# A change to a kernel

A Trainium2 kernel in raw Bass. Each change is traced through the code before it is run; then its result is given, and at the end why.

## The inputs

From the reference program:

~~~python
kernel_name = 'mk_conv_seq_d4_conv_nhwc768_r4_a6371a'
~~~

The reference program's inputs, by name, type and shape:

~~~text
x: float32 [4, 16, 16, 192]
L0_conv_norm1_g: float32 [192]
L0_conv_norm1_b: float32 [192]
L0_conv_qkv_w: float32 [192, 576]
L0_conv_qkv_b: float32 [576]
L0_conv_proj_w: float32 [192, 192]
L0_conv_proj_b: float32 [192]
L0_conv_rel_pos_h: float32 [27, 16]
L0_conv_rel_pos_w: float32 [27, 16]
L0_conv_norm2_g: float32 [192]
L0_conv_norm2_b: float32 [192]
L0_conv_mlp_w1: float32 [192, 768]
L0_conv_mlp_b1: float32 [768]
L0_conv_mlp_w2: float32 [768, 192]
L0_conv_mlp_b2: float32 [192]
L1_conv_wq: float32 [192, 576]
L1_conv_bq: float32 [576]
L1_conv_wk: float32 [192, 576]
L1_conv_bk: float32 [576]
L1_conv_wv: float32 [192, 576]
L1_conv_bv: float32 [576]
L1_conv_rel_pos_0: float32 [31, 48]
L1_conv_rel_pos_1: float32 [31, 48]
L1_conv_wo: float32 [576, 192]
L1_conv_bo: float32 [192]
L1_conv_ln1_scale: float32 [192]
L1_conv_ln1_offset: float32 [192]
L1_conv_ln2_scale: float32 [192]
L1_conv_ln2_offset: float32 [192]
L1_conv_w1: float32 [192, 768]
L1_conv_b1: float32 [768]
L1_conv_w2: float32 [768, 192]
L1_conv_b2: float32 [192]
L2_conv_g1: float32 [192]
L2_conv_beta1: float32 [192]
L2_conv_w_qkv: float32 [192, 576]
L2_conv_b_qkv: float32 [576]
L2_conv_w_proj: float32 [192, 192]
L2_conv_b_proj: float32 [192]
L2_conv_rel_pos_h: float32 [27, 16]
L2_conv_rel_pos_w: float32 [27, 16]
L2_conv_g2: float32 [192]
L2_conv_beta2: float32 [192]
L2_conv_w_fc1: float32 [192, 768]
L2_conv_b_fc1: float32 [768]
L2_conv_w_fc2: float32 [768, 192]
L2_conv_b_fc2: float32 [192]
L3_conv_w1: float32 [2, 8, 24, 24]
L3_conv_b1: float32 [2, 8, 24]
L3_conv_w2: float32 [2, 8, 24, 24]
L3_conv_b2: float32 [2, 8, 24]
~~~

## The kernel

This version passes the check below. Parts that the changes do not touch are left out, as marked.

~~~python
from contextlib import ExitStack
import numpy as np
import concourse.bass as bass
from concourse import mybir
F32 = mybir.dt.float32
F32R = mybir.dt.float32r
ALU = mybir.AluOpType
ACT = mybir.ActivationFunctionType
AX = mybir.AxisListType
NB, IMG, C = 4, 16, 192
TOK = IMG * IMG
NT = NB * TOK
TILES = NT // 128
CK = C // 2
HEADS, HALF = 12, 6
FF = 4 * C
FM = FF // 128
BIG = 1e30
EDGE = 14
STRIP_A = NB * IMG * 2
STRIP_B = NB * 2 * EDGE
NE = STRIP_A + STRIP_B
FREQ = IMG // 2 + 1
MODES = IMG * FREQ
MT = MODES // 2
NBLK, BS = 8, C // 8
SHRINK = 0.01
class Layer:
    def __init__(self, index, head_dim, window, eps, gelu):
        self.index, self.hd, self.win, self.eps, self.gelu = index, head_dim, window, eps, gelu
        self.split = head_dim == 16
        self.pads = IMG % window != 0
        self.dim = HEADS * head_dim
        self.scale = head_dim ** -0.5
        self.per_chunk = CK // head_dim
        self.chunks = HEADS // self.per_chunk
        self.bufs = 1 if self.split else 2
        self.slot = 32 if head_dim == 16 else 64
        self.vcol = 32 if head_dim == 16 else 52
        self.per_group = 128 // self.slot
# ... lines 41 to 45 left out
        self.pc = self.npad // 2
# ... lines 47 to 50 left out
        self.rows = self.max_row + parts
        self.aug_dmas = 5 if self.split else 3
        self.units = 5 if self.pads else 4
LAYERS = [Layer(0, 16, 14, 1e-5, ACT.Gelu), Layer(1, 48, 16, 1e-5, ACT.Gelu_apprx_tanh),
          Layer(2, 16, 14, 1e-6, ACT.Gelu)]
def key_constants(L):
    w, parts = L.win, 2 if L.split else 1
    n = TOK + L.pad_cols
    hot = np.zeros((w, parts, 2, n), np.float32)
    masks = np.zeros((5 if L.pads else 0, n), np.float32)
    ones = np.ones((parts, n), np.float32)
    for kh in range(IMG):
        for kw in range(IMG):
            j = kh * IMG + kw
            hot[w - 1 - kh % w, :, 0, j] = 1
            hot[w - 1 - kw % w, :, 1, j] = 1
            if L.pads:
                masks[kh // w, j] = 1
                masks[2 + kw // w, j] = 1
    for p in range(L.npad):
        kh, kw = divmod(p, w)
        j = TOK + p
        hot[w - 1 - kh, :, 0, j] = 1
        hot[w - 1 - kw, :, 1, j] = 1
        real_h, real_w = kh < IMG - w, kw < IMG - w
        if real_h and real_w:
            masks[0, j] = masks[1, j] = 1
        elif real_h:
            masks[3, j] = 1
        elif real_w:
            masks[1, j] = 1
        else:
            masks[4, j] = 1
    return np.ascontiguousarray(np.concatenate([hot.reshape(-1, n), masks, ones]))
def query_masks():
    m = np.zeros((5, IMG, IMG), np.float32)
    low = np.arange(IMG) < EDGE
    m[0, ~low, :] = -BIG
    m[1, low, :] = -BIG
    m[2, :, ~low] = -BIG
    m[3, :, low] = -BIG
    m[4, :EDGE, :EDGE] = -BIG
    return m.reshape(5, TOK)
def fourier():
    pos = np.arange(IMG)
    h, w, kh, kw = np.meshgrid(pos, pos, pos, np.arange(FREQ), indexing="ij")
    ang = 2 * np.pi * ((h * kh + w * kw) % IMG) / IMG
    cos, sin = np.cos(ang).reshape(TOK, MODES) / IMG, np.sin(ang).reshape(TOK, MODES) / IMG
    weight = np.tile(np.where((np.arange(FREQ) == 0) | (np.arange(FREQ) == FREQ - 1), 1.0, 2.0), IMG)
    fwd = np.concatenate([cos, -sin], 1)
    inv = np.stack([(cos * weight).T, (-sin * weight).T])
    fwd = fwd.reshape(2, 128, 2 * MODES).transpose(1, 0, 2)
    inv = inv.reshape(2, 2, MT, TOK).transpose(2, 1, 0, 3)
    return np.ascontiguousarray(fwd, np.float32), np.ascontiguousarray(inv, np.float32)
class Count:
    def __init__(self, nc, ctx, name, per_layer, step=1):
        self.sem = ctx.enter_context(nc.semaphore(name))
        self.base = [sum(per_layer[:i]) for i in range(len(per_layer) + 1)]
        self.step = step
    def at(self, layer, i):
        return self.sem, self.step * (self.base[layer] + i + 1)
RING = 6
MAX_BANK, SCORE_BANK, TR_BANK, O_BANK = (0, 1), (2, 3, 4), 5, (6, 7)
def attention_steps(L):
    n = L.index
    out = []
    def chunk_units(c):
        return [(kind, c, u) for kind in ("q", "k", "rh", "rw") for u in range(2)]
    if n == 0:
        out += [("ln", 0, 0, 0), ("ln", 0, 1, 2)]
    out += [("v", t, 0, 4 + 2 * (t % 2)) for t in range(TILES)]
    upfront = 1 if L.split else 2
    bank = 0
    for c in range(upfront):
        for unit in chunk_units(c):
            out.append((*unit, bank))
            bank = (bank + 1) % 6
        out += [("aug", h, 0, 0) for h in range(c * L.per_chunk, (c + 1) * L.per_chunk)]
    out += [("max", 0, 0, 0), ("maxT", 0, 0, 0), ("max", 1, 0, 0)]
    first = {0: 1, 1: 0, 2: 1}[n]
    later = [unit for c in range(upfront, L.chunks) for unit in chunk_units(c)]
    per_head = 3 if L.split else 4
    pending, ready, scored = None, upfront * L.per_chunk, 0
    waiting = list(range(ready, HEADS))
    def lay_out_heads():
        while waiting and waiting[0] < ready and waiting[0] - RING < scored:
            out.append(("aug", waiting.pop(0), 0, 0))
    for h in range(HEADS):
        quota = [per_head if h >= first else 0]
        def unit():
            nonlocal ready
            if later and quota[0]:
                quota[0] -= 1
                u = later.pop(0)
                out.append((*u, TR_BANK))
                if u[0] == "rw" and u[2] == 1:
                    ready = (u[1] + 1) * L.per_chunk
                    lay_out_heads()
        if h + 1 < HEADS:
            out.append(("maxT", h + 1, 0, 0))
        unit()
        out.append(("scores", h, 0, 0))
        scored = h + 1
        lay_out_heads()
        if pending is not None:
            out += [("norm", pending, 0, 0), ("norm", pending, 1, 0)]
            pending = None
        unit()
        if h + 2 < HEADS:
            out.append(("max", h + 2, 0, 0))
        unit()
        if h % 2:
            out.append(("pv", h - 1, 0, 0))
            unit()
        if (h + 1) % L.per_group == 0:
            out.append(("copy_o", h // L.per_group, 0, 0))
            pending = h // L.per_group
        unit() if h % 2 == 0 else None
    assert not later
    out += [("norm", pending, 0, 0), ("norm", pending, 1, 0)]
    out += [("proj", t, 0, t % 4) for t in range(4)] + [("ln", 1, 0, 4)]
    out += [("proj", t, 0, t % 4) for t in range(4, TILES)] + [("ln", 1, 1, 6)]
    out += [("up", m, 0, m % 4) for m in range(FM)]
    out += [("down", t, 0, 4 + t % 4) for t in range(4)]
    out += [("up", m, 1, (m + 2) % 4) for m in range(FM)]
    if n + 1 < len(LAYERS):
        out.append(("next_ln", 0, 0, 0))
    out += [("down", t, 0, 4 + t % 4) for t in range(4, TILES)]
    if n + 1 < len(LAYERS):
        out.append(("next_ln", 0, 1, 2))
    return out
def all_steps():
    for L in LAYERS:
        for step, i, u, bank in attention_steps(L):
            if step == "next_ln":
                yield LAYERS[L.index + 1], "ln", i, u, bank
            else:
                yield L, step, i, u, bank
def build(nc, io, out):
    with ExitStack() as ctx:
        _build(nc, ctx, io, out)
def _build(nc, ctx, io, out):
    def sb(where, name, shape, dt=F32):
        return where.enter_context(nc.sbuf_tensor(name, shape, dt))
    def count(name, per_layer, step=1):
        return Count(nc, ctx, name, per_layer, step)
    X = sb(ctx, "X", [128, TILES, C])
    XN = sb(ctx, "XN", [128, TILES, C])
    XT = sb(ctx, "XT", [CK, 2, NT])
    IDN = sb(ctx, "IDN", [128, 128])
    SEL = {s: sb(ctx, f"SEL{s}", [128, 128]) for s in (32, 64)}
    STAT = sb(ctx, "STAT", [128, TILES, 6])
    MV = sb(ctx, "MV", [128, TILES, 2])
    STD = sb(ctx, "STD", [128, TILES])
    RSTD = sb(ctx, "RSTD", [128, TILES])
    EPS = sb(ctx, "EPS", [128, 2])
    WQKV = sb(ctx, "WQKV", [CK, 2, 3 * max(L.dim for L in LAYERS)])
    COL = [sb(ctx, f"COL{L.index}", [128, 8 + 2 * L.chunks + FM]) for L in LAYERS]
    SKB = [sb(ctx, f"SKB{L.index}", [CK, L.chunks]) for L in LAYERS]
    VB = [sb(ctx, f"VB{L.index}", [128, L.dim]) for L in LAYERS]
    B2 = [sb(ctx, f"B2_{L.index}", [128, C]) for L in LAYERS]
    RB = [sb(ctx, f"RB{L.index}", [CK, 2, L.rel, L.per_chunk]) for L in LAYERS]
    PS = ctx.enter_context(nc.psum_tensor("PS", [128, 8, 512], F32))
    mem = []
    for L in LAYERS:
# ... lines 216 to 223 left out
        rw = L.per_chunk * L.win
# ... lines 225 to 235 left out
            m["PP"] = sb(attn, f"PP{n}", [L.pc, 2, 2, NE])
# ... lines 237 to 245 left out
        m["PT"] = sb(attn, f"PT{n}", [128, 2, 2, NT])
# ... lines 247 to 254 left out
    spectral.enter_context(nc.sbuf_tensor("under_mlp", [128, 11000], F32))
    FW = sb(spectral, "FW", [128, 2, 2 * MODES])
    GI = sb(spectral, "GI", [MT, 2, 2, TOK])
    WS = sb(spectral, "WS", [CK, 2, 2, 2, CK])
# ... lines 259 to 262 left out
    XF = sb(spectral, "XF", [CK, 2, 2, NB * MODES])
    O1 = sb(spectral, "O1", [CK, 2, 2, NB * MODES])
    O2 = sb(spectral, "O2", [MT, 2, NB, 2, 2, CK])
    SH = sb(spectral, "SH", [MT, 2, 2, 2 * C])
    Y = sb(spectral, "Y", [128, TILES, C])
    spectral.close()
    def per(f):
        return [f(L) for L in LAYERS] + [0]
    dve_step = ctx.enter_context(nc.semaphore("dve_step"))
    x_in = count("x_in", [1, 0, 0, 0], 16)
    const_in = count("const_in", [4 + 4 * 3, 0, 0, 0], 16)
    wqkv_in = count("wqkv_in", [1, 1, 1, 0], 16)
    wp_in = count("wp_in", [1, 1, 1, 0], 16)
    mlp_in = count("mlp_in", [2, 2, 2, 0], 16)
# ... lines 277 to 282 left out
    pad_values = count("pad_values", per(lambda L: 1 if L.pads else 0))
    pad_keys = count("pad_keys", per(lambda L: L.chunks if L.pads else 0))
    skb_done = count("skb_done", [1, 1, 1, 0])
# ... lines 286 to 289 left out
    xt_done = count("xt_done", [8, 8, 8, 0])
    v_psum = count("v_psum", [TILES] * 3 + [0])
    v_done = count("v_done", [TILES] * 3 + [0])
    two = per(lambda L: 2 * L.chunks)
    two_split = per(lambda L: 2 * L.chunks if L.split else 0)
    psum_of = {kind: count(kind + "_psum", two) for kind in ("q", "k", "rh", "rw")}
# ... lines 296 to 298 left out
    split_hi, split_lo = count("split_hi", two_split), count("split_lo", two_split)
# ... lines 300 to 306 left out
                  for p in (0, 1)]
    scores_psum = count("scores_psum", per(lambda L: HEADS * L.units))
    probs_done = count("probs_done", per(lambda L: HEADS * L.units))
    pv_done = count("pv_done", [HEADS // 2] * 3 + [0])
    o_copied = count("o_copied", per(lambda L: 2 * L.groups))
    sums_psum = count("sums_psum", per(lambda L: 2 * L.groups))
    sums_inv = count("sums_inv", per(lambda L: 2 * L.groups))
# ... lines 314 to 330 left out
    def aug_at(L, h):
        return aug_in[h % RING].at(L.index, (h // RING + 1) * L.aug_dmas - 1)
    def max_row_at(L, h):
        k = 2 if L.split else 1
        return max_row_in[h % 2].at(L.index, (h // 2 + 1) * k - 1)
    def chunk_read(L, c):
        return [aug_at(L, h) for h in range(c * L.per_chunk, (c + 1) * L.per_chunk)]
    def values(L, t, h):
        return mem[L.index]["V"][:, t, h * L.vcol:h * L.vcol + L.slot]
    def image(ap):
        return ap.rearrange("r (b y x) -> r b y x", b=NB, y=IMG)
    def rel_views(L, m, step, c, u, bank, low):
        rows = L.per_chunk * L.win
        tile = m["REL"][c % L.bufs][:, 2 * low + (step == "rw"), :]
        part = slice(8 * u, 8 * u + 8)
        if step == "rh":
            return image(tile)[:, :, part, :], PS[0:rows, bank, :].rearrange("r (y b x) -> r b y x", b=NB, y=8)
        return image(tile)[:, :, :, part], PS[0:rows, bank, :].rearrange("r (x b y) -> r b y x", b=NB, x=8)
    def raw(ap):
        return ap.bitcast(F32) if ap.dtype == F32R else ap
    block = ctx.enter_context(nc.Block())
    @block.sync
    def _(sp):
        sp.dma_start(X[:, :, :], io["x"].rearrange("(t p) c -> p t c", p=128)).then_inc(x_in.sem, 16)
        for dst, src in ((IDN[:, :], io["idn"]), (EPS[:, :], io["eps"]), (SEL[32][:, :], io["sel32"]),
                         (SEL[64][:, :], io["sel64"])):
            sp.dma_start(dst, src).then_inc(const_in.sem, 16)
        for L in LAYERS:
            n = L.index
            for dst, src in ((COL[n][:, :], io[f"col{n}"]), (VB[n][:, :], io[f"vb{n}"].partition_broadcast(128)),
                             (B2[n][:, :], io[f"b2_{n}"].partition_broadcast(128)),
                             (RB[n][:, :, :, :], io[f"rb{n}"])):
                sp.dma_start(dst, src).then_inc(const_in.sem, 16)
        def load_wqkv(n):
            sp.dma_start(WQKV[:, :, 0:3 * LAYERS[n].dim], io[f"wqkv{n}"]).then_inc(wqkv_in.sem, 16)
        def load_attention(L):
            n, m = L.index, mem[L.index]
            rows = L.rows - L.rel_row
            if L.split:
                sp.dma_start(m["KC32"][:, :], io[f"kc{n}"]).then_inc(masks_in.sem, 16)
                sp.dma_start(m["QM32"][:, :], io["qm"]).then_inc(masks_in.sem, 16)
            if n:
                sp.wait_ge(*x_end.at(n - 1, TILES - 1))
            sp.dma_start(m["WP"][:, :, :], io[f"wp{n}"]).then_inc(wp_in.sem, 16)
            if L.split:
                sp.wait_ge(*masks_cast.at(n, 1))
            for s in range(RING):
                kdst = raw(m["KA"][L.rel_row:L.rows, s, :])
                ksrc = raw(m["KC"][:, :]) if L.split else io[f"kc{n}"]
                sp.dma_start(kdst[:, 0:NT].rearrange("r (b t) -> r b t", b=NB),
                             ksrc[:, 0:TOK].unsqueeze(1).broadcast_to([rows, NB, TOK])).then_inc(aug_const.sem, 16)
                if L.split:
                    sp.dma_start(kdst[:, NT:], ksrc[:, TOK:]).then_inc(aug_const.sem, 16)
                    sp.dma_start(raw(m["QA"][L.mask_row:L.max_row, s, :]).rearrange("r (b t) -> r b t", b=NB),
                                 raw(m["QM"][:, :]).unsqueeze(1).broadcast_to([5, NB, TOK]))\
                        .then_inc(aug_const.sem, 16)
        load_wqkv(0)
        load_attention(LAYERS[0])
        for L, step, h, u, bank in all_steps():
            n, m = L.index, mem[L.index]
            if step == "aug":
# ... lines 392 to 420 left out
                for r, part in enumerate((m["NRH"], m["NRL"]) if L.split else (m["NR"],)):
                    sp.dma_start(raw(m["QA"][L.max_row + r:L.max_row + r + 1, s, :]), raw(part[:, p, :]))\
                        .then_inc(max_row_in[p].sem, 16)
            elif step == "scores" and h == HEADS - 1:
                sp.wait_ge(*scores_psum.at(n, L.units * HEADS - 1))
                sp.dma_start(m["W1"][:, :, :], io[f"w1_{n}"]).then_inc(mlp_in.sem, 16)
                sp.dma_start(m["W2"][:, :, :], io[f"w2_{n}"]).then_inc(mlp_in.sem, 16)
                if n + 1 < len(LAYERS):
# ... lines 429 to 446 left out
    def _(pool):
        def prepare(L):
# ... lines 449 to 456 left out
                ins = nc.gpsimd.memset(v[:, t, :, L.hd:L.hd + 1], 1.0)
            ins.then_inc(v_ones.sem, 1)
            if L.pads:
                pool.wait_ge(*const_in.at(0, 15))
                nc.gpsimd.memset(m["BV"][:, :, L.hd + 1:], 0.0)
                nc.gpsimd.memset(m["BV"][:, :, L.hd:L.hd + 1], 1.0)
                nc.gpsimd.tensor_copy(m["BV"][:, :, 0:L.hd],
# ... lines 464 to 470 left out
        for L, step, i, u, bank in all_steps():
# ... lines 472 to 507 left out
                .then_inc(s2_clamped.sem, 1)
    @block.scalar
    def _(act):
        act.wait_ge(*const_in.at(0, 15))
        for L, step, i, u, bank in all_steps():
            n, m = L.index, mem[L.index]
            if step == "ln":
# ... lines 515 to 523 left out
                                         scale=g[:, k:k + 1], bias=g[:, 2 + k:3 + k]).then_inc(xt_done.sem, 1)
            elif step in ("q", "k"):
                if i >= L.bufs and u == 0:
                    for wait in chunk_read(L, i - L.bufs):
                        act.wait_ge(*wait)
                act.wait_ge(*psum_of[step].at(n, 2 * i + u))
                dst = m[step][i % L.bufs][:, u * 512:(u + 1) * 512]
                if step == "q":
# ... lines 532 to 538 left out
            elif step == "rh" or (step == "rw" and L.split):
# ... lines 540 to 544 left out
                nc.scalar.activation(dst, src, ACT.Copy)\
                    .then_inc((rh_hi_done if step == "rh" else rw_hi_done).sem if L.split else rh_done.sem, 1)
            elif step == "scores":
                h = i
                if h >= 2:
                    act.wait_ge(*pv_done.at(n, h // 2 - 1))
                for k in range(L.units):
                    j = L.units * h + k
                    act.wait_ge(*scores_psum.at(n, j))
                    if k < 4:
                        dst, src = m["PT"][:, h % 2, k % 2, (k // 2) * 512:(k // 2 + 1) * 512], \
                            PS[:, SCORE_BANK[j % 3], :]
                    else:
                        dst, src = m["PP"][:, h % 2, :, :], PS[0:L.pc, SCORE_BANK[j % 3], 0:2 * NE]
                    nc.scalar.activation(dst, src, ACT.Exp).then_inc(probs_done.sem, 1)
            elif step == "copy_o":
                act.wait_ge(*pv_done.at(n, (i + 1) * L.per_group // 2 - 1))
                if i:
                    act.wait_ge(*o_done.at(n, 2 * i - 1))
                for k in range(2):
                    nc.scalar.activation(m["OS"][:, k, :], PS[:, O_BANK[k], :], ACT.Copy).then_inc(o_copied.sem, 1)
# ... lines 566 to 584 left out
    def _(dve):
        steps = [0]
        def link(ins):
            steps[0] += 1
            ins.then_inc(dve_step, 1)
            dve.wait_ge(dve_step, steps[0])
        dve.wait_ge(*x_in.at(0, 0))
        for L, step, i, u, bank in all_steps():
            n, m = L.index, mem[L.index]
            if step == "ln":
                s, tiles = i, range(4 * u, 4 * u + 4)
# ... lines 596 to 614 left out
            elif step == "v":
                t = i
                if t == 0:
                    dve.wait_ge(*const_in.at(0, 15))
                    dve.wait_ge(*v_ones.at(n, 0))
                    nc.vector.tensor_scalar(SKB[n][:, :], COL[n][0:CK, 8 + L.chunks:8 + 2 * L.chunks], L.scale,
                                            None, ALU.mult).then_inc(skb_done.sem, 1)
                dve.wait_ge(*v_psum.at(n, t))
                nh = HEADS if L.hd == 16 else HEADS // 2
                v = m["V"][:, t, 0:HEADS * L.vcol].rearrange("p (h d) -> p h d", h=HEADS)
                for g in range(HEADS // nh):
                    ins = nc.vector.tensor_tensor(
                        v[:, g * nh:(g + 1) * nh, 0:L.hd],
                        PS[:, bank + g, 0:nh * L.hd].rearrange("p (h d) -> p h d", h=nh),
                        VB[n][:, g * nh * L.hd:(g + 1) * nh * L.hd].rearrange("p (h d) -> p h d", h=nh), ALU.add)
                ins.then_inc(v_done.sem, 1)
            elif step == "k" and u == 0 and L.pads:
                if i:
                    for wait in chunk_read(L, i - 1):
                        dve.wait_ge(*wait)
                nc.vector.tensor_scalar(m["k"][0][:, NT:],
                                        COL[n][0:CK, 8 + L.chunks + i:9 + L.chunks + i].broadcast_to([CK, L.pad_cols]),
                                        L.scale, None, ALU.mult).then_inc(pad_keys.sem, 1)
# ... lines 638 to 649 left out
                nc.vector.tensor_copy(dst, src).then_inc(rw_done.sem, 1)
            elif step == "max":
                h = i
                if h >= 2:
                    dve.wait_ge(*maxT_psum.at(n, h - 2))
                for k in range(TILES):
                    j = TILES * h + k
                    dve.wait_ge(*max_psum.at(n, j))
                    nc.vector.tensor_reduce(m["NM"][:, h % 2, k:k + 1], PS[:, MAX_BANK[j % 2], 0:TOK + L.npad],
# ... lines 659 to 691 left out
        def shrink(u):
            b, mt = divmod(u, 2)
            dve.wait_ge(*s2_clamped.at(3, u))
            view = "p (c r k) -> p r c k"
            nc.vector.tensor_tensor(O2[:, mt, b, :, :, :], SH[:, 0, u % 2, :].rearrange(view, c=2, r=2),
                                    SH[:, 1, u % 2, :].rearrange(view, c=2, r=2), ALU.subtract)\
                .then_inc(s2_done.sem, 1)
# ... lines 699 to 712 left out
    def _(pe):
        free_by = {}
        def claim(bank, event):
            if bank in free_by:
                pe.wait_ge(*free_by[bank])
            free_by[bank] = event
        def mm(dst, lhsT, rhs, start, stop, loose=False):
            return nc.tensor.matmul(dst, lhsT, rhs, start=start, stop=stop, skip_group_check=loose)
        pe.wait_ge(*const_in.at(0, 15))
        for L, step, i, u, bank in all_steps():
            n, m, D = L.index, mem[L.index], L.dim
            if step == "ln":
# ... lines 725 to 731 left out
                    last.then_inc(xt_psum.sem, 1)
            elif step == "v":
                t = i
                if t == 0:
                    pe.wait_ge(*wqkv_in.at(n, 0))
                pe.wait_ge(*xt_done.at(n, 2 * (t // 4) + 1))
                wide = min(D, 288)
                for g in range(D // wide):
# ... lines 740 to 743 left out
                last.then_inc(v_psum.sem, 1)
            elif step in ("q", "k"):
                c, part = i, int(step == "k")
                claim(bank, (k_done if part else q_done).at(n, 2 * c + u))
                for k in range(2):
                    last = mm(PS[0:CK, bank, :], WQKV[:, k, part * D + c * CK:part * D + (c + 1) * CK],
                              XT[:, k, u * 512:(u + 1) * 512], k == 0, k == 1)
                last.then_inc(psum_of[step].sem, 1)
            elif step in ("rh", "rw"):
                c, axis = i, int(step == "rw")
                claim(bank, (rw_done if axis else rh_done).at(n, 2 * c + u))
                pe.wait_ge(*q_done.at(n, 2 * c + 1))
                rows = L.per_chunk * L.win
                qd = image(m["q"][c % L.bufs][:, :])
# ... lines 758 to 763 left out
            elif step == "max":
                h, s = i, i % RING
                pe.wait_ge(*aug_at(L, h))
                pe.wait_ge(*aug_const.at(n, const_rows[n] - 1))
                for k in range(TILES):
                    j, b = TILES * h + k, k // 2
                    claim(MAX_BANK[j % 2], max_done.at(n, j))
                    keys, wide = m["KA"][0:L.max_row, s, b * TOK:(b + 1) * TOK], TOK
# ... lines 772 to 781 left out
                nc.tensor.transpose(PS[0:TILES, TR_BANK, 0:128], m["NM"][:, h % 2, :], IDN[:, :])\
                    .then_inc(maxT_psum.sem, 1)
            elif step == "scores":
                h, s = i, i % RING
                pe.wait_ge(*max_row_at(L, h))
                for k in range(4):
                    j = L.units * h + k
                    claim(SCORE_BANK[j % 3], probs_done.at(n, j))
                    for b in (2 * (k // 2), 2 * (k // 2) + 1):
                        k0 = b * TOK + (k % 2) * 128
                        last = mm(PS[:, SCORE_BANK[j % 3], (b % 2) * TOK:(b % 2 + 1) * TOK],
                                  m["KA"][:, s, k0:k0 + 128], m["QA"][:, s, b * TOK:(b + 1) * TOK], True, True)
                    last.then_inc(scores_psum.sem, 1)
                if L.pads:
                    j = L.units * h + 4
                    claim(SCORE_BANK[j % 3], probs_done.at(n, j))
                    q = image(m["QA"][:, s, :])
                    for pc in range(2):
                        keys = m["KA"][:, s, NT + pc * L.pc:NT + (pc + 1) * L.pc]
                        dst = PS[0:L.pc, SCORE_BANK[j % 3], pc * NE:(pc + 1) * NE]
                        mm(dst[:, 0:STRIP_A], keys, q[:, :, :, EDGE:], True, True)
                        last = mm(dst[:, STRIP_A:], keys, q[:, :, EDGE:, 0:EDGE], True, True)
                    last.then_inc(scores_psum.sem, 1)
            elif step == "pv":
                pair = (i, i + 1)
                if i % L.per_group == 0:
                    for k in range(2):
                        claim(O_BANK[k], o_copied.at(n, 2 * (i // L.per_group) + k))
                pe.wait_ge(*probs_done.at(n, L.units * (i + 2) - 1))
                if L.pads and i == 0:
                    pe.wait_ge(*pad_values.at(n, 0))
                o = {(h, k): PS[h % L.per_group * L.slot:(h % L.per_group + 1) * L.slot, O_BANK[k], :]
                     for h in pair for k in range(2)}
                for b in range(NB):
                    for kc in range(2):
                        for h in pair:
                            last = mm(o[h, b // 2][:, (b % 2) * TOK:(b % 2 + 1) * TOK], values(L, 2 * b + kc, h),
                                      m["PT"][:, h % 2, kc, b * TOK:(b + 1) * TOK],
                                      b % 2 == 0 and kc == 0, kc == 1, True)
                if L.pads:
                    na, nb = STRIP_A // 2, STRIP_B // 2
                    for k in range(2):
                        for pc in range(2):
# ... lines 825 to 871 left out
        for bank in range(8):
# ... lines 873 to 906 left out
def _pack(inputs):
    def f(name):
        return np.asarray(inputs[name])
    def cols(v, parts):
        return v.reshape(-1, parts).T
    def rows(w, parts):
        return w.reshape(-1, parts, w.shape[-1]).transpose(1, 0, 2)
# ... lines 914 to 917 left out
    for L, (prefix, keys) in zip(LAYERS, names):
        n = L.index
        g1, o1, g2, o2, rh, rw, wp, bp, w1, b1, w2, b2 = (f(prefix + k) for k in keys.split())
# ... lines 921 to 925 left out
        col = np.zeros((128, 8 + 2 * L.chunks + FM), np.float32)
        at = 0
# ... lines 928 to 934 left out
        rb = np.zeros((L.per_chunk, L.hd, 2, L.rel, L.per_chunk), np.float32)
# ... lines 936 to 944 left out
    for slot, row in ((32, 16), (64, 48)):
        sel = np.zeros((128, 128), np.float32)
# ... lines 947 to 949 left out
    arrays["eps"] = np.tile(np.array([1e-5, 1e-6], np.float32), (128, 1))
    arrays["fwd"], arrays["inv"] = fourier()
    per = CK // BS
# ... lines 953 to 961 left out
def kernel(**inputs):
    import concourse.bacc as _bacc
    from concourse.bass_utils import run_bass_kernel_spmd as _run
    nc = _bacc.Bacc("TRN2", target_bir_lowering=False, num_devices=1)
    arrays = _pack(inputs)
    io = {k: nc.dram_tensor(f"in_{k}", v.shape, F32, kind="ExternalInput").ap() for k, v in arrays.items()}
    out = nc.dram_tensor("out_y", (NT, C), F32, kind="ExternalOutput").ap()
    build(nc, io, out)
    r = _run(nc, [{f"in_{k}": v for k, v in arrays.items()}], core_ids=[0])
    return r.results[0]["out_y"].reshape(NB, IMG, IMG, C)
~~~

## The check

Each version is built for the chip and then run in the instruction-level simulator with its race detector on. The run must end, and the outputs must be finite and agree with the reference within bounds. A version can fail by a data race, a semaphore race, a deadlock, NaN or inf, wrong values, a read of memory that it has not written, or a refusal by the build. The simulator fills memory that was never written with NaN and refuses most reads of bytes that still belong to an earlier tile.

## Change 1, to the kernel above

~~~diff
--- before.py
+++ after.py
@@ -51,6 +51,7 @@
         self.rows = self.max_row + parts
         self.aug_dmas = 5 if self.split else 3
         self.units = 5 if self.pads else 4
+        self.per_pair = 2 if self.split else 8
 LAYERS = [Layer(0, 16, 14, 1e-5, ACT.Gelu), Layer(1, 48, 16, 1e-5, ACT.Gelu_apprx_tanh),
           Layer(2, 16, 14, 1e-6, ACT.Gelu)]
 def key_constants(L):
@@ -111,63 +112,75 @@
         return self.sem, self.step * (self.base[layer] + i + 1)
 RING = 6
 MAX_BANK, SCORE_BANK, TR_BANK, O_BANK = (0, 1), (2, 3, 4), 5, (6, 7)
+def alternate(main, extra):
+    taken = 0
+    for i, step in enumerate(main):
+        yield step, False
+        while taken * len(main) < (i + 1) * len(extra):
+            yield extra[taken], True
+            taken += 1
+def spread(main, extra):
+    return [step for step, _ in alternate(main, extra)] if main else extra
 def attention_steps(L):
     n = L.index
     out = []
     def chunk_units(c):
         return [(kind, c, u) for kind in ("q", "k", "rh", "rw") for u in range(2)]
     if n == 0:
-        out += [("ln", 0, 0, 0), ("ln", 0, 1, 2)]
-    out += [("v", t, 0, 4 + 2 * (t % 2)) for t in range(TILES)]
+        out.append(("ln", 0, 0, 0))
     upfront = 1 if L.split else 2
+    early = [(kind, c, 0) for c in range(upfront) for kind in ("q", "k")]
+    out += [(*unit, 4 + k) for k, unit in enumerate(early)]
+    out.append(("ln", 0, 1, 2))
     bank = 0
     for c in range(upfront):
         for unit in chunk_units(c):
-            out.append((*unit, bank))
-            bank = (bank + 1) % 6
+            if unit not in early:
+                out.append((*unit, bank))
+                bank = (bank + 1) % 4
         out += [("aug", h, 0, 0) for h in range(c * L.per_chunk, (c + 1) * L.per_chunk)]
-    out += [("max", 0, 0, 0), ("maxT", 0, 0, 0), ("max", 1, 0, 0)]
-    first = {0: 1, 1: 0, 2: 1}[n]
-    later = [unit for c in range(upfront, L.chunks) for unit in chunk_units(c)]
-    per_head = 3 if L.split else 4
-    pending, ready, scored = None, upfront * L.per_chunk, 0
-    waiting = list(range(ready, HEADS))
+    out += [("v", t, 0, 4 + 2 * (t % 2)) for t in range(TILES)]
+    units = [unit for c in range(upfront, L.chunks) for unit in chunk_units(c)]
+    if L.split:
+        out += [(*units.pop(0), k) for k in range(4)]
+    for h in range(2):
+        out += [("max", h, k, 0) for k in range(4)] + [("maxT", h, 0, 0)]
+    waiting = list(range(upfront * L.per_chunk, HEADS))
+    ready, scored = upfront * L.per_chunk, 0
     def lay_out_heads():
         while waiting and waiting[0] < ready and waiting[0] - RING < scored:
             out.append(("aug", waiting.pop(0), 0, 0))
-    for h in range(HEADS):
-        quota = [per_head if h >= first else 0]
-        def unit():
-            nonlocal ready
-            if later and quota[0]:
-                quota[0] -= 1
-                u = later.pop(0)
-                out.append((*u, TR_BANK))
-                if u[0] == "rw" and u[2] == 1:
-                    ready = (u[1] + 1) * L.per_chunk
+    finished = []
+    for h in range(0, HEADS, 2):
+        main = [("scores", a, k, 0) for a in (h, h + 1) for k in range(L.units)]
+        main += [("pv", h, k, 0) for k in range(L.units if L.pads else NB)]
+        maxima = []
+        if h + 2 < HEADS:
+            for a in (h + 2, h + 3):
+                maxima += [("max", a, k, 0) for k in range(4)] + [("maxT", a, 0, 0)]
+        mine, units = units[:L.per_pair], units[L.per_pair:]
+        extra = [(*unit, TR_BANK) for unit in mine]
+        for k, norm in enumerate(finished):
+            extra.insert(min(1 + 3 * k, len(extra)), norm)
+        finished = []
+        fill = spread(maxima, extra)
+        for step, filled in alternate(main, fill):
+            if not filled:
+                out.append(step)
+                if step[0] == "scores" and step[2] == L.units - 1:
+                    scored = step[1] + 1
                     lay_out_heads()
-        if h + 1 < HEADS:
-            out.append(("maxT", h + 1, 0, 0))
-        unit()
-        out.append(("scores", h, 0, 0))
-        scored = h + 1
-        lay_out_heads()
-        if pending is not None:
-            out += [("norm", pending, 0, 0), ("norm", pending, 1, 0)]
-            pending = None
-        unit()
-        if h + 2 < HEADS:
-            out.append(("max", h + 2, 0, 0))
-        unit()
-        if h % 2:
-            out.append(("pv", h - 1, 0, 0))
-            unit()
-        if (h + 1) % L.per_group == 0:
-            out.append(("copy_o", h // L.per_group, 0, 0))
-            pending = h // L.per_group
-        unit() if h % 2 == 0 else None
-    assert not later
-    out += [("norm", pending, 0, 0), ("norm", pending, 1, 0)]
+            else:
+                out.append(step)
+                if step[0] == "rw" and step[2] == 1:
+                    ready = (step[1] + 1) * L.per_chunk
+                    lay_out_heads()
+        if (h + 2) % L.per_group == 0:
+            g = h // L.per_group
+            out.append(("copy_o", g, 0, 0))
+            finished = [("norm", g, 0, 0), ("norm", g, 1, 0)]
+    out += finished
+    assert not units and not waiting
     out += [("proj", t, 0, t % 4) for t in range(4)] + [("ln", 1, 0, 4)]
     out += [("proj", t, 0, t % 4) for t in range(4, TILES)] + [("ln", 1, 1, 6)]
     out += [("up", m, 0, m % 4) for m in range(FM)]
@@ -176,8 +189,6 @@
     if n + 1 < len(LAYERS):
         out.append(("next_ln", 0, 0, 0))
     out += [("down", t, 0, 4 + t % 4) for t in range(4, TILES)]
-    if n + 1 < len(LAYERS):
-        out.append(("next_ln", 0, 1, 2))
     return out
 def all_steps():
     for L in LAYERS:
@@ -270,7 +281,8 @@
         return [f(L) for L in LAYERS] + [0]
     dve_step = ctx.enter_context(nc.semaphore("dve_step"))
     x_in = count("x_in", [1, 0, 0, 0], 16)
-    const_in = count("const_in", [4 + 4 * 3, 0, 0, 0], 16)
+    first_in = count("first_in", [3, 0, 0, 0], 16)
+    const_in = count("const_in", [2 + 4 * 3 - 1, 0, 0, 0], 16)
     wqkv_in = count("wqkv_in", [1, 1, 1, 0], 16)
     wp_in = count("wp_in", [1, 1, 1, 0], 16)
     mlp_in = count("mlp_in", [2, 2, 2, 0], 16)
@@ -307,7 +319,7 @@
                   for p in (0, 1)]
     scores_psum = count("scores_psum", per(lambda L: HEADS * L.units))
     probs_done = count("probs_done", per(lambda L: HEADS * L.units))
-    pv_done = count("pv_done", [HEADS // 2] * 3 + [0])
+    pv_done = count("pv_done", per(lambda L: HEADS // 2 * L.units))
     o_copied = count("o_copied", per(lambda L: 2 * L.groups))
     sums_psum = count("sums_psum", per(lambda L: 2 * L.groups))
     sums_inv = count("sums_inv", per(lambda L: 2 * L.groups))
@@ -352,15 +364,8 @@
     @block.sync
     def _(sp):
         sp.dma_start(X[:, :, :], io["x"].rearrange("(t p) c -> p t c", p=128)).then_inc(x_in.sem, 16)
-        for dst, src in ((IDN[:, :], io["idn"]), (EPS[:, :], io["eps"]), (SEL[32][:, :], io["sel32"]),
-                         (SEL[64][:, :], io["sel64"])):
-            sp.dma_start(dst, src).then_inc(const_in.sem, 16)
-        for L in LAYERS:
-            n = L.index
-            for dst, src in ((COL[n][:, :], io[f"col{n}"]), (VB[n][:, :], io[f"vb{n}"].partition_broadcast(128)),
-                             (B2[n][:, :], io[f"b2_{n}"].partition_broadcast(128)),
-                             (RB[n][:, :, :, :], io[f"rb{n}"])):
-                sp.dma_start(dst, src).then_inc(const_in.sem, 16)
+        for dst, src in ((IDN[:, :], io["idn"]), (EPS[:, :], io["eps"]), (COL[0][:, :], io["col0"])):
+            sp.dma_start(dst, src).then_inc(first_in.sem, 16)
         def load_wqkv(n):
             sp.dma_start(WQKV[:, :, 0:3 * LAYERS[n].dim], io[f"wqkv{n}"]).then_inc(wqkv_in.sem, 16)
         def load_attention(L):
@@ -385,6 +390,14 @@
                                  raw(m["QM"][:, :]).unsqueeze(1).broadcast_to([5, NB, TOK]))\
                         .then_inc(aug_const.sem, 16)
         load_wqkv(0)
+        for L in LAYERS:
+            n = L.index
+            for dst, src in ((RB[n][:, :, :, :], io[f"rb{n}"]), (VB[n][:, :], io[f"vb{n}"].partition_broadcast(128)),
+                             (B2[n][:, :], io[f"b2_{n}"].partition_broadcast(128)),
+                             (COL[n][:, :], io[f"col{n}"]))[:3 if n == 0 else 4]:
+                sp.dma_start(dst, src).then_inc(const_in.sem, 16)
+        for slot in SEL:
+            sp.dma_start(SEL[slot][:, :], io[f"sel{slot}"]).then_inc(const_in.sem, 16)
         load_attention(LAYERS[0])
         for L, step, h, u, bank in all_steps():
             n, m = L.index, mem[L.index]
@@ -421,7 +434,7 @@
                 for r, part in enumerate((m["NRH"], m["NRL"]) if L.split else (m["NR"],)):
                     sp.dma_start(raw(m["QA"][L.max_row + r:L.max_row + r + 1, s, :]), raw(part[:, p, :]))\
                         .then_inc(max_row_in[p].sem, 16)
-            elif step == "scores" and h == HEADS - 1:
+            elif step == "scores" and h == HEADS - 1 and u == L.units - 1:
                 sp.wait_ge(*scores_psum.at(n, L.units * HEADS - 1))
                 sp.dma_start(m["W1"][:, :, :], io[f"w1_{n}"]).then_inc(mlp_in.sem, 16)
                 sp.dma_start(m["W2"][:, :, :], io[f"w2_{n}"]).then_inc(mlp_in.sem, 16)
@@ -457,7 +470,7 @@
                 ins = nc.gpsimd.memset(v[:, t, :, L.hd:L.hd + 1], 1.0)
             ins.then_inc(v_ones.sem, 1)
             if L.pads:
-                pool.wait_ge(*const_in.at(0, 15))
+                pool.wait_ge(*const_in.at(0, 12))
                 nc.gpsimd.memset(m["BV"][:, :, L.hd + 1:], 0.0)
                 nc.gpsimd.memset(m["BV"][:, :, L.hd:L.hd + 1], 1.0)
                 nc.gpsimd.tensor_copy(m["BV"][:, :, 0:L.hd],
@@ -508,7 +521,7 @@
                 .then_inc(s2_clamped.sem, 1)
     @block.scalar
     def _(act):
-        act.wait_ge(*const_in.at(0, 15))
+        act.wait_ge(*first_in.at(0, 2))
         for L, step, i, u, bank in all_steps():
             n, m = L.index, mem[L.index]
             if step == "ln":
@@ -524,8 +537,12 @@
                                          scale=g[:, k:k + 1], bias=g[:, 2 + k:3 + k]).then_inc(xt_done.sem, 1)
             elif step in ("q", "k"):
                 if i >= L.bufs and u == 0:
-                    for wait in chunk_read(L, i - L.bufs):
-                        act.wait_ge(*wait)
+                    act.wait_ge(*psum_of["rw"].at(n, 2 * (i - L.bufs) + 1))
+                    if L.split:
+                        act.wait_ge(*split_lo.at(n, 2 * (i - 1) + 1))
+                    else:
+                        for wait in chunk_read(L, i - L.bufs):
+                            act.wait_ge(*wait)
                 act.wait_ge(*psum_of[step].at(n, 2 * i + u))
                 dst = m[step][i % L.bufs][:, u * 512:(u + 1) * 512]
                 if step == "q":
@@ -545,20 +562,19 @@
                 nc.scalar.activation(dst, src, ACT.Copy)\
                     .then_inc((rh_hi_done if step == "rh" else rw_hi_done).sem if L.split else rh_done.sem, 1)
             elif step == "scores":
-                h = i
+                h, k = i, u
                 if h >= 2:
-                    act.wait_ge(*pv_done.at(n, h // 2 - 1))
-                for k in range(L.units):
-                    j = L.units * h + k
-                    act.wait_ge(*scores_psum.at(n, j))
-                    if k < 4:
-                        dst, src = m["PT"][:, h % 2, k % 2, (k // 2) * 512:(k // 2 + 1) * 512], \
-                            PS[:, SCORE_BANK[j % 3], :]
-                    else:
-                        dst, src = m["PP"][:, h % 2, :, :], PS[0:L.pc, SCORE_BANK[j % 3], 0:2 * NE]
-                    nc.scalar.activation(dst, src, ACT.Exp).then_inc(probs_done.sem, 1)
+                    act.wait_ge(*pv_done.at(n, L.units * (h // 2 - 1) + (2 * (k // 2) + 1 if k < 4 else 4)))
+                j = L.units * h + k
+                act.wait_ge(*scores_psum.at(n, j))
+                if k < 4:
+                    dst, src = m["PT"][:, h % 2, k % 2, (k // 2) * 512:(k // 2 + 1) * 512], \
+                        PS[:, SCORE_BANK[j % 3], :]
+                else:
+                    dst, src = m["PP"][:, h % 2, :, :], PS[0:L.pc, SCORE_BANK[j % 3], 0:2 * NE]
+                nc.scalar.activation(dst, src, ACT.Exp).then_inc(probs_done.sem, 1)
             elif step == "copy_o":
-                act.wait_ge(*pv_done.at(n, (i + 1) * L.per_group // 2 - 1))
+                act.wait_ge(*pv_done.at(n, (i + 1) * L.per_group // 2 * L.units - 1))
                 if i:
                     act.wait_ge(*o_done.at(n, 2 * i - 1))
                 for k in range(2):
@@ -589,6 +605,7 @@
             ins.then_inc(dve_step, 1)
             dve.wait_ge(dve_step, steps[0])
         dve.wait_ge(*x_in.at(0, 0))
+        dve.wait_ge(*first_in.at(0, 2))
         for L, step, i, u, bank in all_steps():
             n, m = L.index, mem[L.index]
             if step == "ln":
@@ -615,10 +632,8 @@
             elif step == "v":
                 t = i
                 if t == 0:
-                    dve.wait_ge(*const_in.at(0, 15))
                     dve.wait_ge(*v_ones.at(n, 0))
-                    nc.vector.tensor_scalar(SKB[n][:, :], COL[n][0:CK, 8 + L.chunks:8 + 2 * L.chunks], L.scale,
-                                            None, ALU.mult).then_inc(skb_done.sem, 1)
+                    dve.wait_ge(*const_in.at(0, 12))
                 dve.wait_ge(*v_psum.at(n, t))
                 nh = HEADS if L.hd == 16 else HEADS // 2
                 v = m["V"][:, t, 0:HEADS * L.vcol].rearrange("p (h d) -> p h d", h=HEADS)
@@ -628,10 +643,14 @@
                         PS[:, bank + g, 0:nh * L.hd].rearrange("p (h d) -> p h d", h=nh),
                         VB[n][:, g * nh * L.hd:(g + 1) * nh * L.hd].rearrange("p (h d) -> p h d", h=nh), ALU.add)
                 ins.then_inc(v_done.sem, 1)
+            elif step == "q" and i == 0 and u == 0:
+                if n:
+                    dve.wait_ge(*const_in.at(0, 12))
+                nc.vector.tensor_scalar(SKB[n][:, :], COL[n][0:CK, 8 + L.chunks:8 + 2 * L.chunks], L.scale,
+                                        None, ALU.mult).then_inc(skb_done.sem, 1)
             elif step == "k" and u == 0 and L.pads:
                 if i:
-                    for wait in chunk_read(L, i - 1):
-                        dve.wait_ge(*wait)
+                    dve.wait_ge(*split_lo.at(n, 2 * (i - 1) + 1))
                 nc.vector.tensor_scalar(m["k"][0][:, NT:],
                                         COL[n][0:CK, 8 + L.chunks + i:9 + L.chunks + i].broadcast_to([CK, L.pad_cols]),
                                         L.scale, None, ALU.mult).then_inc(pad_keys.sem, 1)
@@ -650,9 +669,9 @@
                 nc.vector.tensor_copy(dst, src).then_inc(rw_done.sem, 1)
             elif step == "max":
                 h = i
-                if h >= 2:
+                if h >= 2 and u == 0:
                     dve.wait_ge(*maxT_psum.at(n, h - 2))
-                for k in range(TILES):
+                for k in range(2 * u, 2 * u + 2):
                     j = TILES * h + k
                     dve.wait_ge(*max_psum.at(n, j))
                     nc.vector.tensor_reduce(m["NM"][:, h % 2, k:k + 1], PS[:, MAX_BANK[j % 2], 0:TOK + L.npad],
@@ -718,7 +737,7 @@
             free_by[bank] = event
         def mm(dst, lhsT, rhs, start, stop, loose=False):
             return nc.tensor.matmul(dst, lhsT, rhs, start=start, stop=stop, skip_group_check=loose)
-        pe.wait_ge(*const_in.at(0, 15))
+        pe.wait_ge(*first_in.at(0, 2))
         for L, step, i, u, bank in all_steps():
             n, m, D = L.index, mem[L.index], L.dim
             if step == "ln":
@@ -732,8 +751,6 @@
                     last.then_inc(xt_psum.sem, 1)
             elif step == "v":
                 t = i
-                if t == 0:
-                    pe.wait_ge(*wqkv_in.at(n, 0))
                 pe.wait_ge(*xt_done.at(n, 2 * (t // 4) + 1))
                 wide = min(D, 288)
                 for g in range(D // wide):
@@ -744,6 +761,8 @@
                 last.then_inc(v_psum.sem, 1)
             elif step in ("q", "k"):
                 c, part = i, int(step == "k")
+                pe.wait_ge(*wqkv_in.at(n, 0))
+                pe.wait_ge(*xt_done.at(n, 2 * u + 1))
                 claim(bank, (k_done if part else q_done).at(n, 2 * c + u))
                 for k in range(2):
                     last = mm(PS[0:CK, bank, :], WQKV[:, k, part * D + c * CK:part * D + (c + 1) * CK],
@@ -751,6 +770,8 @@
                 last.then_inc(psum_of[step].sem, 1)
             elif step in ("rh", "rw"):
                 c, axis = i, int(step == "rw")
+                if n + i + u == 0:
+                    pe.wait_ge(*const_in.at(0, 12))
                 claim(bank, (rw_done if axis else rh_done).at(n, 2 * c + u))
                 pe.wait_ge(*q_done.at(n, 2 * c + 1))
                 rows = L.per_chunk * L.win
@@ -765,7 +786,7 @@
                 h, s = i, i % RING
                 pe.wait_ge(*aug_at(L, h))
                 pe.wait_ge(*aug_const.at(n, const_rows[n] - 1))
-                for k in range(TILES):
+                for k in range(2 * u, 2 * u + 2):
                     j, b = TILES * h + k, k // 2
                     claim(MAX_BANK[j % 2], max_done.at(n, j))
                     keys, wide = m["KA"][0:L.max_row, s, b * TOK:(b + 1) * TOK], TOK
@@ -782,43 +803,43 @@
                 nc.tensor.transpose(PS[0:TILES, TR_BANK, 0:128], m["NM"][:, h % 2, :], IDN[:, :])\
                     .then_inc(maxT_psum.sem, 1)
             elif step == "scores":
-                h, s = i, i % RING
+                h, k, s = i, u, i % RING
                 pe.wait_ge(*max_row_at(L, h))
-                for k in range(4):
-                    j = L.units * h + k
-                    claim(SCORE_BANK[j % 3], probs_done.at(n, j))
+                j = L.units * h + k
+                claim(SCORE_BANK[j % 3], probs_done.at(n, j))
+                if k < 4:
                     for b in (2 * (k // 2), 2 * (k // 2) + 1):
                         k0 = b * TOK + (k % 2) * 128
                         last = mm(PS[:, SCORE_BANK[j % 3], (b % 2) * TOK:(b % 2 + 1) * TOK],
                                   m["KA"][:, s, k0:k0 + 128], m["QA"][:, s, b * TOK:(b + 1) * TOK], True, True)
-                    last.then_inc(scores_psum.sem, 1)
-                if L.pads:
-                    j = L.units * h + 4
-                    claim(SCORE_BANK[j % 3], probs_done.at(n, j))
+                else:
                     q = image(m["QA"][:, s, :])
                     for pc in range(2):
                         keys = m["KA"][:, s, NT + pc * L.pc:NT + (pc + 1) * L.pc]
                         dst = PS[0:L.pc, SCORE_BANK[j % 3], pc * NE:(pc + 1) * NE]
                         mm(dst[:, 0:STRIP_A], keys, q[:, :, :, EDGE:], True, True)
                         last = mm(dst[:, STRIP_A:], keys, q[:, :, EDGE:, 0:EDGE], True, True)
-                    last.then_inc(scores_psum.sem, 1)
+                last.then_inc(scores_psum.sem, 1)
             elif step == "pv":
                 pair = (i, i + 1)
-                if i % L.per_group == 0:
+                if i % L.per_group == 0 and u == 0:
                     for k in range(2):
                         claim(O_BANK[k], o_copied.at(n, 2 * (i // L.per_group) + k))
-                pe.wait_ge(*probs_done.at(n, L.units * (i + 2) - 1))
-                if L.pads and i == 0:
-                    pe.wait_ge(*pad_values.at(n, 0))
+                pe.wait_ge(*probs_done.at(n, L.units * (i + 1) + (2 * (u // 2) + 1 if u < 4 else 4)))
                 o = {(h, k): PS[h % L.per_group * L.slot:(h % L.per_group + 1) * L.slot, O_BANK[k], :]
                      for h in pair for k in range(2)}
-                for b in range(NB):
+                if u < NB:
+                    b = u
+                    if i == 0 and u == 0:
+                        pe.wait_ge(*v_done.at(n, TILES - 1))
                     for kc in range(2):
                         for h in pair:
                             last = mm(o[h, b // 2][:, (b % 2) * TOK:(b % 2 + 1) * TOK], values(L, 2 * b + kc, h),
                                       m["PT"][:, h % 2, kc, b * TOK:(b + 1) * TOK],
                                       b % 2 == 0 and kc == 0, kc == 1, True)
-                if L.pads:
+                else:
+                    if i == 0:
+                        pe.wait_ge(*pad_values.at(n, 0))
                     na, nb = STRIP_A // 2, STRIP_B // 2
                     for k in range(2):
                         for pc in range(2):
~~~

### Trace

1. The diff, in order.
 - `Layer`: adds `per_pair`, 2 if split, else 8.
 - `alternate`, `spread`: new helpers that interleave step lists.
 - `attention_steps`: adds early q/k units for u=0 on banks 4 up, moves `("ln", 0, 1, 2)` behind them for every layer, places v after the upfront units, rotates banks over 0..3, and splits max, scores and pv into units.
 - The second `next_ln` is removed.
 - `first_in` is new (3 DMAs); `const_in` has 13; `pv_done` has HEADS//2*units.
 - SP: constants reordered; the W1/W2 load is gated on the last scores unit.
 - Pool: waits const_in index 12. ACT: waits first_in; new waits before q/k writes; scores per unit.
 - DVE: waits first_in; `SKB` moves to the q step; the pad-key wait changes; max goes by two tiles per unit.
 - PE: waits first_in; q/k wait on wqkv_in and xt_done; rh waits const_in; max, scores and pv go per unit.

2. Constants. `first_in` gets IDN, EPS, COL[0]: 3 increments of 16, and `.at(0, 2)` is 48. `const_in` gets 3+4+4 layer DMAs plus two SEL, 13 in all; `.at(0, 12)` is 208, the full total. VB is read by DVE after that wait in v. RB is first read by PE in rh at n=i=u=0, after the same wait. COL[1] and COL[2] are guarded for SKB by `if n: dve.wait_ge(*const_in.at(0, 12))`. These uses are closed.

3. Layer 0 opening. Split is true, so upfront=1 and early = q(0,0), k(0,0) on banks 4 and 5. PE increments q_psum to 1; ACT waits `psum_of["q"].at(0, 0)`, value 1. After ln half 1, q(0,1) raises it to 2 and ACT waits for 2. Chunk order and index order agree. PE waits `xt_done.at(0, 1)` = 2 for u=0, and 4 for u=1. ACT runs ln 0, then the u=0 units, then ln 1, so that order resolves.

4. Does reuse of the single q buffer in layer 0 lose data? Chunk 1's q(1,0) waits `psum_of["rw"].at(n, 1)`, so PE has finished the relative products that read chunk 0. It also waits `split_lo.at(n, 1)`, the final low-part count of chunk 0. The code that increments split_lo is left out; the printed counts, `2 * L.chunks`, make index 1 the last for chunk 0. The printed lines show no fault here.

5. Probability tiles in layer 0. For h=2, k=0, ACT waits `pv_done.at(n, 5*0+1)`, two pv units. These are b=0 and b=1, the readers of columns 0:512 of PT. For k=2 and 3 the index is 3, covering b=2,3; for k=4 it is 4, the pad unit reading PP. PE's pv for i=0, u=0 waits probs index 5+1=6, head 1's second unit, so both heads' first halves exist. For i=10, u=4 it waits 55+4=59, the last of 60. `copy_o` waits for all pv units of its group. The bounds agree, given one pv increment per step; that line is left out.

6. PSUM accumulation in pv: `b % 2 == 0 and kc == 0` still starts each bank, once per head slot. Layer 0 slots are 32 partitions, so pair members have separate quadrants. Intervening score and max units use banks 0..4 and later q/k units use 5, outside O_BANK 6,7. The start flag cannot clear a neighbour's group through the interleaving.

7. Supply of heads in layer 0. Chunk 1 gives four units before max and two per pair in pairs h=0 and h=2, so rw(1,1) lands in pair 2. `ready` becomes 12 then, before max of head 6 in pair 4. `waiting[0] - RING < scored` admits heads 6 and up as their slots free. No step is left unlaid.

8. Layer 1 opening. Head dim 48 gives split False, per_chunk 96//48=2, chunks 6, upfront=2. The comprehension `for c in range(upfront) for kind in ("q", "k")` gives q(0,0), k(0,0), q(1,0), k(1,0) on banks 4,5,6,7. Then comes `("ln", 0, 1, 2)`. Afterwards c=0 emits q(0,1), k(0,1) and the rest; c=1 follows with q(1,1).

9. Do the counters still match that order? The semaphore is a plain count: `last.then_inc(psum_of[step].sem, 1)`. Actual order for q in layer 1: q(0,0) gives base+1, q(1,0) gives base+2, q(0,1) gives base+3. ACT at q(1,0) executes `act.wait_ge(*psum_of[step].at(n, 2 * i + u))` with index 2, which asks for base+3. At that point only two increments exist. The third must come from PE's q(0,1).

10. Can PE reach q(0,1)? It first executes `pe.wait_ge(*xt_done.at(n, 2 * u + 1))` with u=1, index 3, value base+4. xt_done is incremented in the scalar block: the printed ln tail is the activation ending `.then_inc(xt_done.sem, 1)`. Eight increments per layer over four ln steps are two per step, as the index 1 wait for the first half also requires. ln half 0, through next_ln, supplies 2. The other two belong to ACT's `("ln", 0, 1, 2)` step.

11. ACT's stream follows `all_steps()` in order: ln 0, q(0,0), k(0,0), q(1,0), k(1,0), ln half 1. ACT stands at q(1,0) needing base+3, and ln half 1 is behind it. PE stands no later than q(0,1), needing ACT's ln half 1. Could another producer raise q_psum? All its printed increments are in the PE q/k branch, and layer 1's remaining q units follow q(0,1). Could the k step come first? k(1,0) is later in ACT's stream too. The cycle is closed and does not depend on timing.

12. Does `bufs` alter this? `i >= L.bufs` is 1 >= 2, false, so ACT adds no earlier wait. Layer 2 is split with upfront=1 and would have the sound order of step 3, but it is never reached.

13. Weighing. Layer 0's new accesses close as far as the printed lines show; its hidden split and row-copy code leaves some room for an earlier race. The certain fault is in layer 1: ACT waits for a third q increment while PE waits for the ln half that ACT has not issued. The forecast is a deadlock once layer 1's early units are reached.

Verdict before the run: it deadlocks (chance of passing: 3 in 100).

### Result

The version deadlocked.

~~~text
DeadlockException: Deadlock detected!
simulate(): machine quiescent with 38 timeline(s) still parked — deadlock:
  core 0 I-1107: parked on SemWait { wait: SyncWait { sync_type: semaphore, id: 122, ant_name: Some("q_psum"), wait_mode: sem_ge_imm, wait_value: Some(7), wait_reg: None }, receive_overhead_ns: 8 }
  core 0 I-2180: parked on SemWait { wait: SyncWait { sync_type: semaphore, id: 116, ant_name: Some("std_done"), wait_mode: sem_ge_imm, wait_value: Some(6), wait_reg: None }, receive_overhead_ns: 7 }
[cut]
~~~

## Trying a fix

Steps 9 to 11 found it. `q_psum` for 7 is ACT at q(1,0) in layer 1: base 4, index 2. `std_done` for 6 is likely that layer's second ln half. Message cut. Restricting early units to chunk 0 restores index order and cures `k` too.

~~~diff
--- before.py
+++ after.py
@@ -130,5 +130,5 @@
         out.append(("ln", 0, 0, 0))
     upfront = 1 if L.split else 2
-    early = [(kind, c, 0) for c in range(upfront) for kind in ("q", "k")]
+    early = [(kind, 0, 0) for kind in ("q", "k")]
     out += [(*unit, 4 + k) for k, unit in enumerate(early)]
     out.append(("ln", 0, 1, 2))
~~~

Layer 1 then counts q(0,0), q(0,1), q(1,0), q(1,1), and k likewise, so every wait index follows PE's order and ACT reaches the second ln half. Layers 0 and 2 keep their lists. Chunk 1 gains two units on banks 0 to 3, guarded by `claim`. The remaining risk is a race in layer 0 or 2, where `chunk_read` was dropped before reuse of single buffers and the relative-copy waits are left out. Chance of passing: 72 in 100.

The patched version passed the check.

The patch cures the fault. It gives up only the early q and k units of chunk 1 in layer 1. Emitting `("ln", 0, 1, 2)` before the unpatched early units would not be a full mend. It would open the cycle, but q(1,0) would still come before q(0,1). If ACT raises `q_done` once per q step, as the waits suggest (those lines are left out), q(1,0) would bring it to the count of `q_done.at(n, 1)`, and PE's rh(0,0) could read the q tile before q(0,1) is written (not run).

## Why change 1 failed

A wait whose index is computed from the unit number stands for exactly that unit only while the increments of that plain counter are issued in the same order. This comes from the code: `at` turns an index into a count, and the semaphore does not record which unit raised it. Before the change, each upfront chunk emitted both of its q units, and both of its k units, before the next chunk began, so position and index agreed. The hang page of the Trainium skill names unsatisfiable semaphore waits as a cause of hangs, so a chip would hang too (not run).

The trace in hindsight. The forecast was right. Steps 9 to 11 decided it, and they hold. Step 4 rested on the left-out `split_lo` increments, step 5 on the left-out pv increment, and step 10 inferred two `xt_done` increments per ln step from the totals. PE may already stand inside ln half 1, which step 11's "no later than q(0,1)" allows. The result confirms that layer 0 completes its q units, and the patched version, which leaves layer 0's step list as it was, settles for the simulator the doubts about that layer's hidden split and row-copy code.

To carry over. When a reordering moves units whose waits use a computed index into a plain counting semaphore, list the new issue order for every layer configuration and compare each unit's position with its index. A unit that comes later than its index says may be waited for too little, which is a race unless another wait covers it. A unit that comes earlier is waited for longer than it needs, which is harmless unless the missing increment depends on work behind the waiter.
